# A change to a kernel

A Trainium2 kernel in raw Bass. Each change is traced through the code before it is run; then its result is given, and at the end why.

## The kernel

This version passes the check below. Parts that the changes do not touch are left out, as marked.

~~~python
from contextlib import ExitStack, contextmanager
import itertools
import numpy as np
import concourse.bass as bass
from concourse import mybir
def build_program(nc, t, out):
    f32, i32 = mybir.dt.float32, mybir.dt.int32
    ALU, ACT, AX = mybir.AluOpType, mybir.ActivationFunctionType, mybir.AxisListType
    ds = bass.ds
    P = 128
    N, D = t["x"].shape
    E, ED = t["edge_attr_16"].shape
    LAYERS = t["L1_gnn_W1"].shape[0]
    HEADS, DK = t["L0_gnn_rel_att"].shape[:2]
    J = 4
    CHUNK = J * P
    CHUNKS = -(-E // CHUNK)
    EP = CHUNKS * CHUNK
    WINDOWS = -(-N // P)
    NP = WINDOWS * P
    PAD_DST = NP - 1
    assert PAD_DST >= N
    STEPS = CHUNKS + WINDOWS - 1
    LAST = STEPS
    assert STEPS % 2 == 0 and CHUNKS % 4 == 0 and WINDOWS % 2 == 1
    RING = 7
    GROUP = 7
    assert CHUNKS % RING == 0 and WINDOWS % GROUP == 0
    FLAT = EP // P
    FH = J * HEADS
    AGGW = D + HEADS + 1
    COLS = D + HEADS + 1
# ... lines 33 to 44 left out
    N_STEP = LAST + 1
    N_AGG = LAST + 1
    ctx = ExitStack()
    with ctx:
        def sb(name, shape, dt=f32):
            return ctx.enter_context(nc.sbuf_tensor(name, shape, dt))
        def pb(name, shape, dt=f32):
            return ctx.enter_context(nc.psum_tensor(name, shape, dt))
        def sem(name):
# ... lines 54 to 60 stand in the diff
        kv_d = dram("kv_rows", (NP, 2 * D))
        tab_d = dram("node_rows", (2, NP, D))
        v_d = dram("value_rows_by_edge", (CHUNKS, P, J * D))
        score_d = dram("scores_by_edge", (EP * HEADS,))
        weight_d = dram("weights_by_edge", (EP * HEADS,))
        attr_sorted_d = dram("edge_attr_sorted", (EP, ED))
        gate_d = dram("gates_by_edge", (CHUNKS, P, J * D))
        words_d = dram("step_words_by_field", (5, 2 * P), i32)
        away_d = dram("distances_by_step", (2 * P, CHUNK))
# ... lines 70 to 77 left out
        scan_a = q_res[:, :, :].rearrange("p w d -> p (w d)")[:, 0:FLAT * HEADS]
        scan_b = sums[:, 0:FLAT * HEADS]
        rows = sb("rows", [P, RING * J * COLS])
# ... lines 81 to 83 left out
        ring = slots_of(rows[:, :])
        dst_rows = rows[:, 0:RING * CHUNK].rearrange("p (s e) -> p s e", s=RING)
        vals = rows[:, :].rearrange("p (s j k) -> p s j k", s=RING, j=J)
# ... lines 87 to 94 left out
        sum_words = early[0:1, 0:TURNS_ * SUM_WORDS].bitcast(i32).rearrange("a (i n) -> a i n", n=SUM_WORDS)
        row_words = early[0:1, TURNS_ * SUM_WORDS:TURNS_ * (SUM_WORDS + ROW_WORDS)].bitcast(i32)\
# ... lines 97 to 115 left out
        dst_flat = nodes[:, 2 * GROUP_WORDS:2 * GROUP_WORDS + FLAT]
# ... lines 117 to 119 left out
        part = sb("part", [P, 2, FH])
        group_nmr = sb("group_nmr", [P, GROUP])
# ... lines 122 to 131 stand in the diff
        same_next = dst_words[:, FLAT:2 * FLAT]
        from_left = dst_words[:, 2 * FLAT:3 * FLAT]
        from_right = dst_words[:, 3 * FLAT:4 * FLAT]
        sort_mine = rows[:, 0:FLAT]
# ... lines 136 to 142 stand in the diff
        edge_nb = sb("edge_nb", [P, 2])
        iota_f = sb("iota_f", [P, P])
# ... lines 145 to 148 left out
        last_i = early[0:1, 2 * CHUNKS:3 * CHUNKS].bitcast(i32)
        last_step = early[0:1, 3 * CHUNKS:4 * CHUNKS]
        free_at = sb("free_at", [1, CHUNKS], i32)
# ... lines 152 to 157 left out
        div_i = sb("div_i", [P, WINDOWS], i32)
        table_f = sb("table_f", [P, 3, 2])
        pos_f = sb("pos_f", [P, 3, 2])
        tabi = sb("tabi", [P, 2], i32)
        word = sb("word", [P, 5, 2], i32)
        chunk_of = sb("chunk_of", [P, 2], i32)
# ... lines 164 to 170 stand in the diff
        dinv = sb("dinv", [P, WINDOWS])
        group_stats = sb("group_stats", [P, GROUP, 6])
# ... lines 173 to 195 left out
        zeros = sb("zeros", [P, (EP - E) * ED // P])
# ... lines 197 to 209 left out
        consts_made = sem("consts_made")
        padded = sem("padded")
        padded_stored = sem("padded_stored")
# ... lines 213 to 257 left out
        sources_moved = sem("sources_moved")
        edges_moved = sem("edges_moved")
# ... lines 260 to 265 stand in the diff
        spilled = [sem(f"spilled{r}") for r in range(RING)]
        dst_row_landed = [sem(f"dst_row_landed{r}") for r in range(RING)]
# ... lines 268 to 277 left out
        segsum_ready = sem("segsum_ready")
# ... lines 279 to 284 left out
        gates_added = sem("gates_added")
# ... lines 286 to 313 left out
        L1_PASS = 2
        CONV_PASS = L1_PASS + LAYERS
        LIN_PASS = CONV_PASS + 2
        GATE_TURNS = CHUNKS // UNROLL
        assert CHUNKS % UNROLL == 0 and UNROLL % 2 == 0 and GATE_TURNS < LAST // UNROLL
        sum_no = lambda k: k - 1
        WORD_LOADS = 11
        N_ODD = LAST + 3
        onehot_no = lambda k, s: k * N_ONEHOT + s + (1 if isinstance(k, int) and k == 0 else N_ODD - N_ONEHOT + 1)\
            + (2 * (k - CONV_PASS) if isinstance(k, int) and k > CONV_PASS else 0)
        GROUPS = WINDOWS // GROUP
        def wait_alone(eng, name, semaphore, value):
            eng.wait_ge(semaphore, value).then_inc(waits_alone[name], 1)
        def one_before(value, count):
            return nc.s_assert_within(value - 1, 0, count - 2, skip_runtime_bounds_check_because="it is inside an If of value != 0")
        class Chain:
            def __init__(self, eng, semaphore, base=0):
                self.eng, self.sem, self.base, self.n = eng, semaphore, base, 0
            def __call__(self, ins, alone=False):
                ins.then_inc(self.sem, 1)
                self.n += 1
                if alone:
# ... lines 336 to 339 left out
        class StepRow:
            def __init__(self, rows, at):
                self.rows, self.at = rows, at
            def get(self, field, most, step=0):
                shift, mask = field
                value = (self.rows[self.at + step] >> shift) & mask
                return nc.s_assert_within(value, 0, most, skip_runtime_bounds_check_because="the table holds no more")
            def ends(self, step):
                return (self.rows[self.at + step] >> END_[0]) != 0
        def each_step(eng, name, body, after=None, buffers=2, behind=None, turns=(0, LAST // UNROLL)):
# ... lines 350 to 353 left out
            def make_turn(i):
                rows_, regs = load_rows(i * UNROLL)
                for n in range(UNROLL):
                    body(i * UNROLL + (n + 1), (n + 1) % buffers, i * (UNROLL // 2) + (n + 1) // 2, StepRow(rows_, n + 1 + BEFORE))
                    if behind is not None and n + 1 in behind:
                        turn_ = StepRow(rows_, UNROLL + BEFORE)
                        with eng.If(turn_.ends(-1 - UNROLL)):
                            behind[n + 1](turn_.get(GROUP_, GROUPS - 1, -1 - UNROLL))
                if after is not None:
                    after(i * UNROLL + UNROLL, StepRow(rows_, UNROLL + BEFORE))
                for r in regs:
                    eng.free_register(r)
# ... lines 366 to 371 left out
            if end - begin == 1:
                make_turn(begin)
            else:
                with engine_loop(eng, begin, end) as i:
                    make_turn(i)
        def engine_loop(eng, first, end):
            return eng.Fori(first, end)
        def each_turn(eng, name, table, columns, body, turns=(0, LAST // UNROLL)):
            def make_turn(i):
                regs = [eng.alloc_register(f"{name}_word{n}_{next(load_no)}") for n in range(columns.stop - columns.start)]
                eng.load(regs, table[0:1, ds(i, 1), columns].rearrange("a i n -> a (i n)"))
                body(i, [eng.snap(r, donate=True) for r in regs])
                for r in regs:
                    eng.free_register(r)
            begin, end = turns
            if end - begin == 1:
                make_turn(begin)
            else:
                with engine_loop(eng, begin, end) as i:
                    make_turn(i)
# ... lines 392 to 399 left out
        def up_to(value, most):
            return nc.s_assert_within(value, 0, most, skip_runtime_bounds_check_because="the table holds no more")
# ... lines 402 to 424 left out
        def is_first(s):
            return isinstance(s, int) and s == 0
        def if_unsorted(eng, name):
# ... lines 428 to 430 left out
            return eng.If(eng.snap(flag, min_val=0, max_val=EP) != 0)
        ATTR_SPLIT = next(q for q in range(128, 0, -1) if E % q == 0 and q % 16 == 0) if E % 16 == 0 else 1
        full = (E // FLAT)
        rest = E - full * FLAT
# ... lines 435 to 460 left out
        @block.sync
# ... lines 462 to 468 stand in the diff
                sp.dma_start(tile_[full:full + 1, 0:rest], t[name][full * FLAT:E].rearrange("(p i) -> p i", p=1))\
                    .then_inc(dst_loaded, 16)
            whole = (N // P) * P
            sp.dma_start(x_res[:, 0:N // P, :], t["x"][0:whole, :].rearrange("(w p) d -> p w d", p=P))\
# ... lines 473 to 480 stand in the diff
                sp.dma_start(dst, src).then_inc(params_loaded, 16)
            sp.wait_ge(padded_stored, 32)
            sp.wait_ge(consts_made, 3)
            flat_rows = dst_d.rearrange("(p i) -> p i", p=P)
            sp.dma_start(edge_nb[1:P, 0:1], flat_rows[0:P - 1, FLAT - 1:FLAT]).then_inc(nb_loaded, 16)
            sp.dma_start(edge_nb[0:P - 1, 1:2], flat_rows[1:P, 0:1]).then_inc(nb_loaded, 16)
            with if_unsorted(sp, "sp"):
                sp.wait_ge(attr_padded, 32)
                with sp.Fori(0, FLAT) as i:
                    wait_alone(sp, "sp", batches_moved, i + 1)
                    sp.dma_start(sort_attr, attr_d.rearrange("(p i) k -> p i k", p=P)[:, ds(i, 1), :]
# ... lines 492 to 498 stand in the diff
                sp.dma_start(edge_nb[1:P, 0:1], flat_rows[0:P - 1, FLAT - 1:FLAT]).then_inc(sort_reloaded, 16)
                sp.dma_start(edge_nb[0:P - 1, 1:2], flat_rows[1:P, 0:1]).then_inc(sort_reloaded, 16)
                sp.wait_ge(sort_reloaded, 64)
            sp.dma_start(last_f[0:1, :], dst_d.rearrange("(a c i) -> a c i", a=1, i=CHUNK)[:, :, CHUNK - 1])\
# ... lines 503 to 518 left out
            dst_by_chunk = dst_d.rearrange("(c a i) -> c a i", a=1, i=CHUNK)
# ... lines 520 to 522 left out
                sp.dma_start(by_chunk(score_d)[:, ds(turn * RING, RING), :], score[:, ds(turn * RING, RING), :])\
                    .then_inc(scores_stored, 16)
# ... lines 525 to 542 stand in the diff
                            .then_inc(dst_row_landed[r], 16)
                    if kind == "edges":
                        sp.dma_start(gates[:, r, :, :], gate_d[ds(c, 1)].rearrange("c p (j d) -> p (c j) d", d=D))\
                            .then_inc(gates_landed[r], 16)
                    if kind == "values":
# ... lines 548 to 552 left out
                def spill(c, r, turn):
                    wait_alone(sp, "sp", rows_landed[r], (turn + 1) * (16 * J))
                    sp.dma_start(v_d[ds(c, 1)].rearrange("c p (j d) -> p (c j) d", d=D),
                                 kv_rows[:, r, :, D:2 * D]).then_inc(spilled[r], 16)
                def follow(turn, r):
# ... lines 558 to 571 stand in the diff
                    fill(r, r)
                    if kind == "scores" and r >= 1:
                        tell_dst_row(r - 1, 0)
                    if kind == "scores" and r >= SPILL_LAG:
# ... lines 576 to 582 stand in the diff
                        if kind == "scores":
                            wait_alone(sp, "sp", read_sem, freed[early + r])
                            sp.wait_ge(spilled[r], turn * 16).then_inc(slot_free, 1)
                        elif gathers:
                            sp.wait_ge(read_sem, freed[early + r] + read_base).then_inc(slot_free, 1)
                        else:
                            wait_alone(sp, "sp", read_sem, freed[early + r] + read_base)
                        fill(turn * RING + r, r)
                        if kind == "values" and r == 0 and more:
                            load_weights(turn + 1, 1 - half)
                        if kind == "scores":
                            follow(turn, r)
                            if r == 1 and early:
# ... lines 596 to 610 stand in the diff
                        spill((TURNS - 1) * RING + r, r, TURNS - 1)
            def load_words():
# ... lines 613 to 630 left out
            chunk_pass(0, "scores", products_made, 0, also=load_words)
            for r in range(RING):
                sp.wait_ge(spilled[r], 16 * (CHUNKS // RING))
            sp.wait_ge(score_added, N_STEP)
            store_scores(TURNS - 2)
            store_scores(TURNS - 1)
# ... lines 637 to 647 left out
            def load_weights(turn, half):
                sp.dma_start(score[:, ds(turn * RING, RING), :], by_chunk(weight_d)[:, ds(turn * RING, RING), :])\
                    .then_inc(weights_loaded[half], 16)
            load_weights(0, 0)
            chunk_pass(1, "values", segsum_ready, 0, also=lambda: load_weights(1, 1))
            def layer_loads(l):
                one = lambda a: a[ds(l, 1)]
                sp.dma_start(w1[:, :], one(t["L1_gnn_W1"]).rearrange("l a b -> (l a) b")).then_inc(layer_weights, 16)
                sp.dma_start(w2[:, :], one(t["L1_gnn_W2"]).rearrange("l a b -> (l a) b")).then_inc(layer_weights, 16)
                sp.dma_start(b1_col[:, :], one(t["L1_gnn_b1"]).rearrange("l a -> a l")).then_inc(layer_weights, 16)
                for n, name in enumerate(("L1_gnn_b2", "L1_gnn_gamma", "L1_gnn_beta")):
# ... lines 659 to 675 stand in the diff
                           allow_small_or_imprecise_dtypes=True)
            nc.gpsimd.iota(node_id[:, :], [[P, WINDOWS + 1]], base=0, channel_multiplier=1,
# ... lines 678 to 689 left out
            nc.gpsimd.memset(ident[:, :], 0.0).then_inc(consts_made, 1)
            pool.wait_ge(consts_made, 2)
            nc.gpsimd.affine_select(out=ident[:, :], in_=ident[:, :], compare_op=ALU.not_equal, fill=1.0,
                                    base=0, pattern=[[-1, P]], channel_multiplier=1).then_inc(consts_made, 1)
            with if_unsorted(pool, "pool"):
                pool.sem_inc(batches_moved, 1)
# ... lines 696 to 712 stand in the diff
                pairs_before = 0 if first else (k - 1) * (CHUNKS // (2 * RING))
                gates_before = (k - L1_PASS) * (CHUNKS // RING)
                def tell_rows(r, turn):
                    if gated:
                        wait_alone(pool, "pool", gates_landed[r], (gates_before + turn + 1) * 16)
                    pool.wait_ge(rows_landed[r], (before + turn + 1) * (16 * J)).then_inc(rows_ready, 1)
                def body(c, n, pair):
                    half, r = divmod(n, RING)
                    turn = pair * 2 + half
                    if r == 0:
                        pool.wait_ge(idx_loaded[half], (pairs_before + pair + 1) * 16)
                    wait_alone(pool, "pool", slot_free, before * RING + c + 1)
# ... lines 725 to 731 stand in the diff
                        elif j == J - 2 and not is_first(c):
                            tell_rows((r - 1) % RING, turn if r >= 1 else turn - 1)
                each_chunk(pool, 2 * RING, body)
                for r in range(RING - 2 if first else RING - 1, RING):
                    tell_rows(r, CHUNKS // RING - 1)
# ... lines 737 to 740 left out
            gather_pass(0, kv_d)
# ... lines 742 to 744 left out
            for g in range(2):
                pool.indirect_dma_start(away_rows[:, g, :], None, dst_d.rearrange("(c e) -> c e", e=CHUNK),
                                        bass.IndirectOffsetOnAxis(ap=chunk_of[:, g:g + 1], axis=0)).then_inc(away_fetched, 16)
            wait_alone(pool, "pool", weights_loaded[0], 16)
            nc.gpsimd.memset(vals[:, :, :, D + HEADS:COLS], 1.0).then_inc(ones_set, 1)
            def weigh(c, n, pair):
                half, r = divmod(n, RING)
                if r == 0:
                    wait_alone(pool, "pool", weights_loaded[half], (pair + 1) * 16)
                wait_alone(pool, "pool", values_landed[r], (pair * 2 + half + 1) * 16)
# ... lines 755 to 760 left out
                        .to_broadcast([P, J, HEADS, DK]),
                    op=ALU.mult).then_inc(weighted, 1)
# ... lines 763 to 772 stand in the diff
            pe.wait_ge(consts_made, 3)
            pe.wait_ge(order_counted, 1)
            nc.tensor.matmul(ps_mm[1][:, 0:1], ones_row[:, :], sort_small[:, 0:1], start=True, stop=True)\
                .then_inc(order_summed, 1)
            with if_unsorted(pe, "pe"):
                pe.wait_ge(sort_tri_made, 1)
                with pe.Fori(0, NP) as i:
                    wait_alone(pe, "pe", sort_counted, i + 1)
                    nc.tensor.matmul(ps_mm[1][:, 0:1], sort_tri, sort_run[:, FLAT - 1:FLAT], start=True, stop=True)
                    nc.tensor.matmul(ps_mm[1][:, 1:2], ones_row[:, :], sort_run[:, FLAT - 1:FLAT], start=True, stop=True)\
# ... lines 783 to 795 left out
            def project(w, u):
                pe.wait_ge(h0t_ready, w + 1)
                if not (isinstance(w, int) and w < 2):
# ... lines 799 to 801 left out
            def turn_h0(w, u, turn):
                pe.wait_ge(h0_ready, w + 1)
                if not (isinstance(w, int) and w < 2):
# ... lines 805 to 822 left out
            def spread_with_gates(s, u, turn, row):
# ... lines 824 to 830 left out
                if isinstance(s, int) and s == CHUNKS:
# ... lines 832 to 873 left out
            def sum_weighted(slot, u, marked_by, marked):
                pe.wait_ge(marked_by, marked)
                for j in range(J):
                    last = nc.tensor.matmul(seg_four[u][:, 0:COLS], onehots[:, u, j, :], chunk_words(rows, slot, j * COLS, COLS),
                                            start=j == 0, stop=j == J - 1)
                last.then_inc(segsum_ready, 1)
            def attend_steps(i, words):
                marked = [pe.compute_val(i * UNROLL + (N_ONEHOT + 1 + n)) for n in range(1, UNROLL + 1)]
                with clamped(pe, words[5:5 + UNROLL], 1, CHUNKS) as counts:
                    for n in range(1, UNROLL + 1):
                        slot = up_to(words[n - 1], (RING - 1) * SLOT)
                        pe.wait_ge(weighted, counts[n - 1])
                        for j in range(J):
                            pe.lower_ap(chunk_words(rows, slot, j * COLS, COLS))
                        sum_weighted(slot, n % 4, onehot_ready, marked[n - 1])
                        part = {1: attend_turn, 2: attend_sum}.get(n)
# ... lines 890 to 898 left out
            with pe.Fori(0, LAYERS) as l:
# ... lines 900 to 913 left out
                def add_gates(slot, u, marked):
# ... lines 915 to 921 left out
                    last.then_inc(gates_added, 1)
                def sum_messages(u, told):
# ... lines 924 to 927 left out
                    last.then_inc(segsum_ready, 1)
# ... lines 929 to 939 left out
                def layer_steps(i, words, more):
# ... lines 941 to 945 left out
                    for n in range(1, UNROLL + 1):
# ... lines 947 to 953 left out
                        part = {1: layer_turn, 2: layer_hidden, 3: layer_sum}.get(n)
# ... lines 955 to 961 left out
            for i_conv in range(3):
# ... lines 963 to 980 left out
                def sum_rows(slot, u, marked):
# ... lines 982 to 985 left out
                    last.then_inc(segsum_ready, 1)
                pe.wait_ge(rows_ready, n_conv * CHUNKS + 1)
                sum_rows(0, 0, onehot_no(k, 0))
                def conv_steps(i, words):
# ... lines 990 to 992 left out
                    for n in range(1, UNROLL + 1):
# ... lines 994 to 998 left out
                        part = parts.get(n)
# ... lines 1000 to 1007 left out
        def _(act):
            act.sem_inc(node_t_ready, 1)
            act.wait_ge(consts_made, 2)
            for dst, src in loads_once()[FIRST_LOADS:]:
                act.dma_start(dst, src).then_inc(params_loaded, 16)
# ... lines 1013 to 1078 left out
            def store_group(n, g, table):
                wait_alone(act, "act", group_done, n * GROUPS + g + 1)
                act.dma_start(tab_d[ds(table, 1), ds(g * (GROUP * P), GROUP * P), :].rearrange("t (w p) d -> p (t w) d", p=P),
# ... lines 1082 to 1084 left out
            def store_out(g):
                act.wait_ge(group_done, sum_no(LIN_PASS) * GROUPS + g + 1)
                if isinstance(g, int) and g == GROUPS - 1:
# ... lines 1088 to 1130 left out
            with act.Fori(0, LAYERS) as l:
# ... lines 1132 to 1140 left out
                add_base = act.snap(l * N_STEP)
                def relu(u, added):
                    act.wait_ge(gates_added, added)
# ... lines 1144 to 1161 left out
            for i in range(3):
                k = CONV_PASS + i
                if i < 2:
                    store = lambda g: store_group(sum_no(k), g, (LAYERS + i + 1) % 2)
# ... lines 1166 to 1168 left out
                with engine_loop(act, 0, GROUPS - 1) as g:
                    copy_group(sum_no(k), g, copies)
                    store(g)
                copy_group(sum_no(k), GROUPS - 1, copies)
                store(GROUPS - 1)
        @block.vector
        def _(dve):
# ... lines 1176 to 1178 left out
            dve.wait_ge(consts_made, 3)
            OPS_ROOT = 13
            def inverse_root(do, y, x, add, v, t):
                do(V.tensor_scalar(v, x, add, None, ALU.add))
                do(V.tensor_single_scalar(t.bitcast(i32), v.bitcast(i32), 1, ALU.arith_shift_right))
                do(V.tensor_scalar(y.bitcast(i32), t.bitcast(i32), -1.0, float(0x5F3759DF), ALU.mult, ALU.add))
                do(V.tensor_scalar(v, v, -0.5, None, ALU.mult))
                for _ in range(3):
                    do(V.tensor_tensor(t, y, y, ALU.mult))
                    do(V.tensor_tensor(t, t, v, ALU.mult))
# ... lines 1189 to 1195 stand in the diff
                V.bn_stats(stats[:, ds(w, 1), :].rearrange("p w d -> p (w d)"),
                           x_res[:, ds(w, 1), :].rearrange("p w d -> p (w d)")).then_inc(stats_made, 1)
            dve.wait_ge(stats_made, WINDOWS)
            for w in range(WINDOWS):
                V.bn_aggr(mv[:, w, :], stats[:, w, :]).then_inc(stats_made, 1)
# ... lines 1201 to 1207 stand in the diff
            chain(V.tensor_reduce(sort_small[:, 0:1], sort_run, AX.X, ALU.add))
            dve.sem_inc(order_counted, 1)
            dve.wait_ge(order_summed, 1)
            V.tensor_copy(unsorted[:, :], ps_mm[1][0:1, 0:1]).then_inc(order_known, 1)
            with if_unsorted(dve, "dve"):
                node, below, ahead = sort_small[:, 1:2], sort_small[:, 2:3], sort_small[:, 3:4]
                own = Chain(dve, sort_chain)
                own(V.tensor_scalar(sort_tri, iota_f[:, :], node_id[:, 0:1], None, ALU.is_gt))
# ... lines 1216 to 1222 stand in the diff
                    own(V.tensor_tensor_scan(sort_run, sort_mine, zero_col[:, :].to_broadcast([P, FLAT]), 0.0,
                                             ALU.add, ALU.add), alone=True)
                    dve.sem_inc(sort_counted, 1)
                    wait_alone(dve, "dve", sort_summed, i + 1)
                    own(V.tensor_tensor(ahead, below, ps_mm[1][:, 0:1], ALU.add), alone=True)
                    own(V.tensor_tensor(below, below, ps_mm[1][:, 1:2], ALU.add), alone=True)
                    own(V.scalar_tensor_tensor(sort_run, sort_run, ahead, sort_mine, ALU.add, ALU.mult), alone=True)
                    own(V.tensor_tensor(sort_pos, sort_pos, sort_run, ALU.add), alone=True)
                    own(V.tensor_scalar(node, node, 1.0, None, ALU.add), alone=True)
                    assert own.n == OPS_NODE
# ... lines 1233 to 1242 stand in the diff
            chain(V.tensor_copy(last_i[:, :], last_f[:, :]))
            chain(V.tensor_single_scalar(last_i[:, :], last_i[:, :], P.bit_length() - 1, ALU.arith_shift_right))
# ... lines 1245 to 1247 left out
            for v, off in enumerate((0, 1, 1 - UNROLL)):
                chain(V.tensor_scalar(sid[:, v, :], step_id[:, :], float(off - BEFORE), None, ALU.add))
# ... lines 1250 to 1254 left out
            chain(V.tensor_scalar(cf[:, :, :], cnt[:, :, :], float(CHUNKS - 1), None, ALU.min))
            chain(V.tensor_tensor(wf[:, :, :], sid[:, :, :], cf[:, :, :], ALU.subtract))
            chain(V.tensor_scalar(wf[:, :, :], wf[:, :, :], float(WINDOWS), 0.0, ALU.min, ALU.max))
            def divide(x, by, quotient, remainder):
                assert all((n * (65536 // by + 1)) >> 16 == n // by for n in range(256))
                whole_i, whole = div_i[0:x.shape[0], 0:x.shape[1]], div[0:x.shape[0], 0:x.shape[1]]
                chain(V.tensor_scalar(whole_i, x, float(65536 // by + 1), None, ALU.mult))
# ... lines 1262 to 1265 left out
                chain(V.scalar_tensor_tensor(remainder, whole, -float(by), x, ALU.mult, ALU.add))
# ... lines 1267 to 1271 left out
            V.tensor_scalar(word[:, SUM_, :], wf[:, 0, :], float(AGGW), None, ALU.mult)
            V.tensor_scalar(word[:, SLOTS_, :], slot_f, float(SLOT), None, ALU.mult)
# ... lines 1274 to 1276 left out
            V.tensor_scalar(base_of[:, :], wf[:, 0, :], float(P), None, ALU.mult)
            V.tensor_copy(word[:, ENDED_, :], group_f).then_inc(words_made, 1)
            dve.wait_ge(words_made, 1)
            chain(V.scalar_tensor_tensor(end_f, end_f, float(1 << END_[0] - GROUP_[0]), group_f, ALU.mult, ALU.add))
            chain(V.scalar_tensor_tensor(end_f, end_f, float(1 << GROUP_[0] - WIN_[0]), wf[:, 0, :], ALU.mult, ALU.add))
            chain(V.scalar_tensor_tensor(end_f, end_f, float(1 << WIN_[0] - SLOT_[0]), slot_f, ALU.mult, ALU.add))
            chain(V.scalar_tensor_tensor(tabi[:, :], end_f, float(1 << SLOT_[0]), cf[:, 0, :], ALU.mult, ALU.add))
            dve.sem_inc(table_made, 1)
            dve.wait_ge(params_loaded, 16 * len(loads_once()))
            chain(V.tensor_scalar(pri[:, :], pri[:, :], float(DK) ** -0.5, None, ALU.mult))
# ... lines 1287 to 1300 left out
            def keep_qkv(w, b, turn):
                u = b % 2
                dve.wait_ge(qkv_ready, w + 1)
                if not (isinstance(turn, int) and turn == 0):
# ... lines 1305 to 1320 left out
            def add_scores(count, u, c):
                dve.wait_ge(partial_made, count)
                if not (isinstance(count, int) and count == 1):
                    dve.wait_ge(score_added, count - 1)
                mine = score[:, ds(c, 1), :].rearrange("p c k -> p (c k)")
                V.tensor_tensor(mine, mine, part[:, u, :], ALU.add).then_inc(score_added, 1)
            def score_step(s, u, turn, row):
# ... lines 1328 to 1341 left out
                V.tensor_reduce(part[:, u, :].rearrange("p (j h) -> p j h", j=J), prod.rearrange("p j (h d) -> p j h d", d=DK), AX.X, ALU.add)\
                    .then_inc(partial_made, 1)
            each_step(dve, "dve", score_step)
            add_scores(N_STEP, LAST % 2, CHUNKS - 1)
            dve.wait_ge(score_added, N_STEP)
            dve.wait_ge(nb_loaded, 32)
            chain(V.tensor_tensor(same_prev[:, 1:FLAT], dst_flat[:, 1:FLAT], dst_flat[:, 0:FLAT - 1], ALU.is_equal))
            chain(V.tensor_tensor(same_prev[:, 0:1], dst_flat[:, 0:1], edge_nb[:, 0:1], ALU.is_equal))
            chain(V.tensor_copy(same_next[:, 0:FLAT - 1], same_prev[:, 1:FLAT]))
            chain(V.tensor_tensor(same_next[:, FLAT - 1:FLAT], dst_flat[:, FLAT - 1:FLAT], edge_nb[:, 1:2], ALU.is_equal))
# ... lines 1352 to 1355 left out
            for n, whole in ((1, from_left[:, FLAT - 1:FLAT]), (3, from_right[:, 0:1])):
# ... lines 1357 to 1410 left out
            def sum_pass(k, start, finish, depth, halves=2):
# ... lines 1412 to 1415 left out
                dve.wait_ge(segsum_ready, base)
# ... lines 1417 to 1421 left out
                def steps_of(i, words):
                    upto = [dve.compute_val(i * UNROLL + base + n) for n in range(UNROLL + 2)]
                    for n in range(1, UNROLL + 1):
# ... lines 1425 to 1429 left out
                        dve.wait_ge(segsum_ready, upto[n])
# ... lines 1431 to 1502 left out
            def attend_steps(i, words):
                upto = [dve.compute_val(i * UNROLL + n) for n in range(1, UNROLL + 2)]
                for n in range(1, UNROLL + 1):
# ... lines 1506 to 1510 left out
                    dve.wait_ge(segsum_ready, upto[n - 1])
# ... lines 1512 to 1533 left out
            OPS_LAYER, OPS_RESIDUAL = OPS_STATISTICS + 4, 1 + OPS_NORM + 1
            with dve.Fori(0, LAYERS) as l:
# ... lines 1536 to 1542 left out
                def finish_layer(g):
# ... lines 1544 to 1558 left out
                    with dve.If(l == LAYERS - 1):
                        own = Chain(dve, residual_chain, g * OPS_RESIDUAL)
# ... lines 1561 to 1568 left out
            for i in range(3):
# ... lines 1570 to 1576 left out
                def finish_conv(g):
                    do = Chain(dve, group_chain[2 + i], g * OPS_CONV[i])
                    if i == 2:
                        V.tensor_tensor(of_half(x_res, g, 0), of_half(x_res, g, 0), summed(0), ALU.add)
                        V.tensor_tensor(of_half(x_res, g, 1), of_half(x_res, g, 1), summed(1), ALU.add).then_inc(node_finished, 1)
                        wait_alone(dve, "dve", node_finished, sum_no(k) * GROUPS + g + 2)
                        dve.sem_inc(group_done, 1)
                    else:
# ... lines 1585 to 1594 left out
                        else:
                            do(V.scalar_tensor_tensor(grp(x_res, g), grp(h_res, g), 0.0, grp(x_res, g), ALU.max, ALU.add),
                               alone=True)
# ... lines 1598 to 1619 left out
~~~

## The check

Each version is built for the chip and then run in the instruction-level simulator with its race detector on. The run must end, and the outputs must be finite and agree with the reference within bounds. A version can fail by a data race, a semaphore race, a deadlock, NaN or inf, wrong values, a read of memory that it has not written, or a refusal by the build. The simulator fills memory that was never written with NaN and refuses most reads of bytes that still belong to an earlier tile.

## Change 1, to the kernel above

~~~diff
--- before.py
+++ after.py
@@ -54,7 +54,7 @@
             return ctx.enter_context(nc.semaphore(name))
         def dram(name, shape, dt=f32):
             return nc.dram_tensor(name, shape, dt).ap()
-        src_d = dram("src_padded", (2, EP), i32)
+        src_d = dram("src_padded", (EP,), i32)
         attr_d = dram("edge_attr_padded", (EP, ED))
         dst_d = dram("dst_padded", (EP,))
         steps_d = dram("step_table_rows", (2 * P,), i32)
@@ -122,10 +122,12 @@
         group_rstd = sb("group_rstd", [P, GROUP])
         attr_t = sb("attr_t", [P, 2, P])
         idx = sb("idx", [P, 2, RING, J], i32)
+        idx_all = sb("idx_all", [P, CHUNKS * J], i32)
+        stats = idx_all[:, 0:WINDOWS * 6].bitcast(f32).rearrange("p (w k) -> p w k", k=6)
         ea_in = sb("ea_in", [P, 2, J * ED])
         agg_words = sums[:, :]
         int_flat = agg_words[:, 0:FLAT].bitcast(i32)
-        src_flat = agg_words[:, FLAT:3 * FLAT].bitcast(i32).rearrange("p (t i) -> p t i", t=2)
+        src_flat = agg_words[:, FLAT:2 * FLAT].bitcast(i32)
         cmp = agg_words[:, 3 * FLAT:3 * FLAT + CHUNKS]
         dst_words = rows[:, :]
         same_prev = dst_words[:, 0:FLAT]
@@ -136,7 +138,7 @@
         sort_run = rows[:, FLAT:2 * FLAT]
         sort_pos = rows[:, 2 * FLAT:3 * FLAT]
         sort_tri = msg[:, 0, 0, 0:P]
-        sort_src, sort_idx, sort_dst = idx[:, 0, 1, :], idx[:, 0, 0, :], part[:, 0, 0:1]
+        sort_src, sort_idx, sort_dst = idx[:, 0, 1, 0:1], idx[:, 0, 0, 0:1], part[:, 0, 0:1]
         sort_attr = ea_in[:, 0, 0:ED]
         sort_small = sb("sort_small", [P, 4])
         unsorted = sb("unsorted", [1, 1], i32)
@@ -164,7 +166,6 @@
         base_of = sb("base_of", [P, 2])
         steps = sb("steps", [1, 2 * P], i32)
         ones_row = sb("ones_row", [P, P])
-        stats = sb("stats", [P, WINDOWS, 6])
         mv = sb("mv", [P, WINDOWS, 2])
         rstd = sb("rstd", [P, WINDOWS])
         nmr = sb("nmr", [P, WINDOWS])
@@ -260,6 +261,7 @@
         batches_moved = sem("batches_moved")
         sort_reloaded = sem("sort_reloaded")
         idx_loaded = [sem("idx_loaded0"), sem("idx_loaded1")]
+        all_loaded = [sem("all_loaded0"), sem("all_loaded1")]
         rows_landed = [sem(f"rows_landed{r}") for r in range(RING)]
         gates_landed = [sem(f"gates_landed{r}") for r in range(RING)]
         values_landed = [sem(f"values_landed{r}") for r in range(RING)]
@@ -462,7 +464,7 @@
         def _(sp):
             sp.wait_ge(consts_made, 1)
             even = full - full % 16
-            for tile_, name in ((int_flat[:, :], "dst"), (src_flat[:, 0, :], "src")):
+            for tile_, name in ((int_flat[:, :], "dst"), (src_flat[:, :], "src")):
                 for a, b in ((0, even), (even, full)):
                     sp.dma_start(tile_[a:b, :], t[name][a * FLAT:b * FLAT].rearrange("(p i) -> p i", p=b - a))\
                         .then_inc(dst_loaded, 16)
@@ -473,8 +475,8 @@
                 .then_inc(x_loaded, 16)
             sp.wait_ge(cleared, 1)
             sp.dma_start(x_res[0:N - whole, N // P, :], t["x"][whole:N, :]).then_inc(x_loaded, 16)
-            sp.wait_ge(padded, 2)
-            sp.dma_start(src_d.rearrange("t (p i) -> p t i", p=P), src_flat[:, :, :]).then_inc(padded_stored, 16)
+            sp.wait_ge(padded, 1)
+            sp.dma_start(src_d.rearrange("(p i) -> p i", p=P), src_flat[:, :]).then_inc(padded_stored, 16)
             sp.dma_start(dst_d.rearrange("(p i) -> p i", p=P), dst_flat[:, :]).then_inc(padded_stored, 16)
             sp.wait_ge(consts_made, 2)
             for dst, src in loads_once()[:FIRST_LOADS]:
@@ -492,7 +494,7 @@
                                  .rearrange("p i k -> p (i k)")).then_inc(sort_attr_loaded, 16)
                 sp.wait_ge(sort_attr_loaded, 16 * FLAT)
                 sp.wait_ge(edges_moved, 32 * FLAT)
-                sp.wait_ge(sources_moved, 32 * FLAT)
+                sp.wait_ge(sources_moved, 16 * FLAT)
                 sp.dma_start(attr_d.rearrange("(q r) k -> q (r k)", q=P), attr_sorted_d.rearrange("(q r) k -> q (r k)", q=P))\
                     .then_inc(sort_reloaded, 16)
                 sp.dma_start(dst_flat[:, :], flat_rows).then_inc(sort_reloaded, 16)
@@ -525,18 +527,23 @@
             TURNS = CHUNKS // RING
             SPILL_LAG = 4
             assert LAST + 1 <= 255 and TURNS % 2 == 0 and TURNS >= 6 and 1 <= SPILL_LAG < RING
-            idx_by_turn = src_d.rearrange("t (g c p j) -> t g p c j", c=RING, p=P, j=J)
+            idx_by_turn = src_d.rearrange("(g c p j) -> g p c j", c=RING, p=P, j=J)
             def load_free(first, count):
                 regs = [sp.alloc_register(f"free_at{i}_{next(load_no)}") for i in range(count)]
                 sp.load(regs, free_at[0:1, ds(first, count)])
                 return [sp.snap(r, donate=True) & 255 for r in regs], regs
-            def chunk_pass(k, kind, read_sem, read_base, table=0, also=None):
+            def chunk_pass(k, kind, read_sem, read_base, also=None):
                 gathers = kind != "values"
                 before = 0 if kind == "scores" else (k - 1) * TURNS
                 gates_before = (k - L1_PASS) * TURNS
-                def load_idx(turn, half):
-                    sp.dma_start(idx[:, half, :, :], idx_by_turn[ds(table, 1), ds(turn, 1)].rearrange("t g p c j -> p (t g c) j"))\
+                def load_idx(turn, half, pair):
+                    if kind == "scores":
+                        wait_alone(sp, "sp", all_loaded[half], (pair + 1) * 16)
+                    sp.dma_start(idx[:, half, :, :].rearrange("p c j -> p (c j)"), idx_all[:, ds(turn * (RING * J), RING * J)])\
                         .then_inc(idx_loaded[half], 16)
+                def load_all(turn, half):
+                    sp.dma_start(idx_all[:, ds(turn * (RING * J), RING * J)].rearrange("p (c j) -> p c j", j=J),
+                                 idx_by_turn[ds(turn, 1)].rearrange("g p c j -> p (g c) j")).then_inc(all_loaded[half], 16)
                 def fill(c, r):
                     if kind == "scores":
                         sp.dma_start(dst_rows[:, r, :], dst_by_chunk[ds(c, 1), 0, :].broadcast_to([P, CHUNK]))\
@@ -558,14 +565,19 @@
                     tell_dst_row((r - 1) % RING, turn if r >= 1 else turn - 1)
                     back = r >= SPILL_LAG
                     spill(turn * RING + (r - SPILL_LAG), (r - SPILL_LAG) % RING, turn if back else turn - 1)
+                if kind == "scores":
+                    for turn in range(2):
+                        load_all(turn, turn)
                 if gathers:
-                    load_idx(0, 0)
+                    load_idx(0, 0, 0)
                 if kind in ("edges", "rows"):
                     wait_alone(sp, "sp", group_stored, (k - 1) * (16 * GROUPS))
                     wait_alone(sp, "sp", segsum_ready, N_STEP * sum_no(k))
                 wait_alone(sp, "sp", read_sem, read_base)
                 if gathers:
-                    load_idx(1, 1)
+                    load_idx(1, 1, 0)
+                if kind == "scores":
+                    load_all(2, 0)
                 for r in range(RING):
                     if gathers:
                         sp.sem_inc(slot_free, 1)
@@ -576,7 +588,7 @@
                         spill(r - SPILL_LAG, r - SPILL_LAG, 0)
                 if also is not None:
                     also()
-                def make_turn(turn, half, more=True):
+                def make_turn(turn, half, pair, more=True):
                     early = 0 if isinstance(turn, int) and turn == 1 else 1
                     freed, regs = load_free(turn * RING - (RING + early), RING + early)
                     for r in range(RING):
@@ -596,15 +608,17 @@
                                 wait_alone(sp, "sp", score_added, freed[0])
                                 store_scores(turn - 2)
                     if gathers and more:
-                        load_idx(turn + 1, 1 - half)
+                        if kind == "scores" and not (isinstance(turn, int) and turn + 2 >= TURNS):
+                            load_all(turn + 2, half)
+                        load_idx(turn + 1, 1 - half, pair + half)
                     for reg in regs:
                         sp.free_register(reg)
-                make_turn(1, 1)
+                make_turn(1, 1, 0)
                 with engine_loop(sp, 0, TURNS // 2 - 2) as i:
-                    make_turn(i * 2 + 2, 0)
-                    make_turn(i * 2 + 3, 1)
-                make_turn(TURNS - 2, 0)
-                make_turn(TURNS - 1, 1, more=False)
+                    make_turn(i * 2 + 2, 0, i + 1)
+                    make_turn(i * 2 + 3, 1, i + 1)
+                make_turn(TURNS - 2, 0, TURNS // 2 - 1)
+                make_turn(TURNS - 1, 1, TURNS // 2 - 1, more=False)
                 if kind == "scores":
                     tell_dst_row(RING - 1, TURNS - 1)
                     for r in range(RING - SPILL_LAG, RING):
@@ -659,17 +673,17 @@
                     sp.dma_start(b2_row[:, n, :], one(t[name]).broadcast_to([P, D])).then_inc(layer_weights, 16)
             with sp.Fori(0, LAYERS) as l:
                 k = l + L1_PASS
-                chunk_pass(k, "edges", gates_added, l * N_STEP, l & 1, also=lambda: layer_loads(l))
+                chunk_pass(k, "edges", gates_added, l * N_STEP, also=lambda: layer_loads(l))
             sp.wait_ge(gates_added, LAYERS * N_STEP)
             for n in range(3):
                 k = CONV_PASS + n
-                chunk_pass(k, "rows", segsum_ready, N_STEP * sum_no(k), (LAYERS + n) % 2)
+                chunk_pass(k, "rows", segsum_ready, N_STEP * sum_no(k))
             sp.wait_ge(out_stored, 16 * (GROUPS + 1))
         @block.gpsimd
         def _(pool):
             nc.gpsimd.memset(int_flat[:, :], PAD_DST)
             nc.gpsimd.memset(zeros[:, :], 0.0)
-            nc.gpsimd.memset(src_flat[:, :, :], 0).then_inc(consts_made, 1)
+            nc.gpsimd.memset(src_flat[:, :], 0).then_inc(consts_made, 1)
             nc.gpsimd.memset(x_res[:, N // P:WINDOWS, :], 0.0).then_inc(cleared, 1)
             nc.gpsimd.memset(edge_nb[:, :], -1.0)
             nc.gpsimd.iota(iota_f[:, :], [[1, P]], base=0, channel_multiplier=0,
@@ -696,17 +710,16 @@
                 with pool.Fori(0, FLAT) as i:
                     wait_alone(pool, "pool", sort_ready, i + 1)
                     wait_alone(pool, "pool", sort_attr_loaded, (i + 1) * 16)
-                    place = lambda n: bass.IndirectOffsetOnAxis(ap=sort_idx[:, n:n + 1], axis=0)
-                    sources = src_d.rearrange("t (e a) -> (t e) a", a=1)
-                    for n in range(2):
-                        pool.indirect_dma_start(sources, place(n), sort_src[:, n:n + 1], None).then_inc(sources_moved, 16)
-                    pool.indirect_dma_start(dst_d.rearrange("(e a) -> e a", a=1), place(0), sort_dst, None)\
+                    place = bass.IndirectOffsetOnAxis(ap=sort_idx, axis=0)
+                    pool.indirect_dma_start(src_d.rearrange("(e a) -> e a", a=1), place, sort_src, None)\
+                        .then_inc(sources_moved, 16)
+                    pool.indirect_dma_start(dst_d.rearrange("(e a) -> e a", a=1), place, sort_dst, None)\
                         .then_inc(edges_moved, 16)
-                    pool.indirect_dma_start(attr_sorted_d, place(0), sort_attr, None).then_inc(edges_moved, 16)
-                    wait_alone(pool, "pool", sources_moved, (i + 1) * 32)
+                    pool.indirect_dma_start(attr_sorted_d, place, sort_attr, None).then_inc(edges_moved, 16)
+                    wait_alone(pool, "pool", sources_moved, (i + 1) * 16)
                     wait_alone(pool, "pool", edges_moved, (i + 1) * 32)
                     pool.sem_inc(batches_moved, 1)
-            def gather_pass(k, table, gated=False):
+            def gather_pass(k, table, part_=0, gated=False):
                 first = isinstance(k, int) and k == 0
                 target = kv_rows if first else ring
                 before = 0 if first else (k - 1) * (CHUNKS // RING)
@@ -725,7 +738,8 @@
                     for j in range(J):
                         pool.indirect_dma_start(
                             target[:, r, j, :], None, table,
-                            bass.IndirectOffsetOnAxis(ap=idx[:, half, r, j:j + 1], axis=0)).then_inc(rows_landed[r], 16)
+                            bass.IndirectOffsetOnAxis(ap=idx[:, half, r, j:j + 1], axis=0),
+                            element_offset=part_ * (NP * D)).then_inc(rows_landed[r], 16)
                         if first:
                             if j == 0 and not (isinstance(c, int) and c < 2):
                                 tell_rows((r - 2) % RING, turn if r >= 2 else turn - 1)
@@ -763,10 +777,11 @@
             each_chunk(pool, 2 * RING, weigh)
             pool.wait_ge(weighted, CHUNKS)
             tables = tab_d.rearrange("t n d -> (t n) d")
-            with pool.Fori(0, LAYERS) as l:
-                gather_pass(l + L1_PASS, tables, gated=True)
+            with pool.Fori(0, LAYERS // 2) as two:
+                for n in range(2):
+                    gather_pass(two * 2 + (L1_PASS + n), tables, n, gated=True)
             for n in range(3):
-                gather_pass(CONV_PASS + n, tables)
+                gather_pass(CONV_PASS + n, tables, (LAYERS + n) % 2)
         @block.tensor
         def _(pe):
             pe.sem_inc(node_turned, 1)
@@ -1189,7 +1204,6 @@
                     do(V.scalar_tensor_tensor(y, t, 1.5, y, ALU.add, ALU.mult))
             dve.wait_ge(dst_loaded, 96)
             V.tensor_copy(dst_flat[:, :], int_flat[:, :]).then_inc(padded, 1)
-            V.tensor_scalar(src_flat[:, 1, :], src_flat[:, 0, :], float(NP), None, ALU.add).then_inc(padded, 1)
             dve.wait_ge(cleared, 1)
             dve.wait_ge(x_loaded, 32)
             with dve.Fori(0, WINDOWS) as w:
@@ -1201,7 +1215,7 @@
             dve.wait_ge(stats_made, 2 * WINDOWS)
             inverse_root(chain, rstd[:, :], mv[:, :, 1], EPS, root_all[:, 0, :], root_all[:, 1, :])
             V.scalar_tensor_tensor(nmr[:, :], mv[:, :, 0], -1.0, rstd[:, :], ALU.mult, ALU.mult).then_inc(ln_ready, 1)
-            dve.wait_ge(padded, 2)
+            dve.wait_ge(padded, 1)
             dve.wait_ge(nb_loaded, 32)
             chain(V.tensor_tensor(sort_run[:, 1:FLAT], dst_flat[:, 0:FLAT - 1], dst_flat[:, 1:FLAT], ALU.is_gt))
             chain(V.tensor_tensor(sort_run[:, 0:1], edge_nb[:, 0:1], dst_flat[:, 0:1], ALU.is_gt))
@@ -1216,7 +1230,7 @@
                 own(V.memset(sort_small[:, :], 0.0))
                 own(V.memset(sort_pos, -1.0))
                 dve.sem_inc(sort_tri_made, 1)
-                OPS_NODE, OPS_MOVE, began = 7, 4, own.n
+                OPS_NODE, OPS_MOVE, began = 7, 3, own.n
                 with dve.Fori(0, NP) as i:
                     own = Chain(dve, sort_chain, i * OPS_NODE + began)
                     own(V.tensor_scalar(sort_mine, dst_flat[:, :], node, None, ALU.is_equal), alone=True)
@@ -1233,10 +1247,9 @@
                 with dve.Fori(0, FLAT) as i:
                     wait_alone(dve, "dve", batches_moved, i + 1)
                     own = Chain(dve, sort_chain, i * OPS_MOVE + (began + NP * OPS_NODE))
-                    own(V.tensor_copy(sort_src[:, 0:2], src_flat[:, :, ds(i, 1)].rearrange("p t i -> p (t i)")), alone=True)
+                    own(V.tensor_copy(sort_src, src_flat[:, ds(i, 1)]), alone=True)
                     own(V.tensor_copy(sort_dst, dst_flat[:, ds(i, 1)]), alone=True)
-                    own(V.tensor_copy(sort_idx[:, 0:1], sort_pos[:, ds(i, 1)]), alone=True)
-                    own(V.tensor_scalar(sort_idx[:, 1:2], sort_pos[:, ds(i, 1)], float(EP), None, ALU.add), alone=True)
+                    own(V.tensor_copy(sort_idx, sort_pos[:, ds(i, 1)]), alone=True)
                     assert own.n == OPS_MOVE
                     dve.sem_inc(sort_ready, 1)
             dve.wait_ge(lasts_loaded, 16)
~~~

### Trace

1. The diff in order:
 - `src_d` shrinks from (2, EP) to (EP,).
 - `idx_all` [P, CHUNKS*J] i32 is new, `stats` becomes an fp32 view of its first WINDOWS*6 words, and the separate `stats` goes. `src_flat` becomes one FLAT.
 - `sort_src` and `sort_idx` become [P, 1].
 - Two semaphores, `all_loaded0/1`, are added.
 - SP stores one source copy, waits `padded` for 1 and waits `sources_moved` for 16*FLAT.
 - `load_idx` copies from `idx_all` into `idx`. `load_all` fills `idx_all` in the scores pass. `make_turn` takes `pair`. The `table` argument goes.
 - Pool clears one source half, scatters one source column, and gathers with `element_offset=part_ * (NP * D)`. The layer loop becomes LAYERS // 2 trips of two passes.
 - DVE drops the `+NP` and `+EP` operations. OPS_MOVE goes from 4 to 3.

2. Source staging. Pool clears `src_flat` and increments `consts_made`; SP waits 1, then loads with `dst_loaded`. There are two names with two DMAs each, plus the remainder, so the 96 is unchanged. DVE waits 96, then its copy to `dst_flat` increments `padded`. Does SP's store of `src_flat` still follow the source loads, now that the DVE operation on it is gone? The increment comes from an instruction after `dve.wait_ge(dst_loaded, 96)`, and that count covers the source DMAs. SP waits `padded` 1, so the order carries over. One increment remains and both printed waits ask for 1. `padded_stored` still gets two increments of 16 against the wait of 32.

3. Sort branch. Per batch, Pool issues one source scatter (+16) and two others (+32); the waits are (i+1)*16 and (i+1)*32, and SP's final wait is 16*FLAT. DVE issues three `own` copies, so `assert own.n == OPS_MOVE` holds at 3, and the base i*3 + (began + NP*7) is consistent. Trip 0 writes `idx[:, 0, 1, 0:1]` and `idx[:, 0, 0, 0:1]`; trip 1 waits `batches_moved` 2, which Pool gives only after its DMAs landed. Closed.

4. `stats` inside `idx_all`: can `load_all(0, 0)` overwrite statistics still being read? DVE writes them with `bn_stats`, reads them with `bn_aggr`, then runs `dve.wait_ge(stats_made, 2 * WINDOWS)`. Only later does its copy into `unsorted` increment `order_known`. SP passes `with if_unsorted(sp, "sp")` before the scores pass. The lines 428 to 430 inside it are left out, but the branch needs the value in `unsorted`; moreover SP afterwards waits on loops and tables from DVE. In the unsorted case `batches_moved` also depends on DVE being past that point. The statistics are therefore dead when `load_all` is reached.

5. Does the view fit? It needs WINDOWS*6 <= CHUNKS*4. The sizes are not printed. The allocation change is 4*(4*CHUNKS - 6*WINDOWS) bytes; with CHUNKS+WINDOWS bounded by 255, it stays at a few KiB at most, and a total cannot be formed. The first word of each partition is 4-byte aligned, so the fp32 view is legal for VectorE.

6. `load_all` counts against waits. Start: turns 0 and 1 are issued, giving `all_loaded[0]`=16 and `[1]`=16. `load_idx(0,0,0)` waits [0] for 16; `load_idx(1,1,0)` waits [1] for 16; only then is `load_all(2,0)` issued. The Trainium skill's DMA page warns that two DMAs in flight on one semaphore can fill an intermediate count. Does that arise here? Turn 2's DMA is issued after the wait for turn 0 passed, so no.
 - Turn 1 (half 1, pair 0): `load_all(3,1)`, then `load_idx(2,0,1)` waits [0] for 32, from turns 0 and 2.
 - Turn 2 (half 0, pair 1): `load_all(4,0)`, then `load_idx(3,1,1)` waits [1] for 32, from 1 and 3.
 - Turn 3 (half 1, pair 1): `load_all(5,1)`, then `load_idx(4,0,2)` waits [0] for 48, from 0, 2 and 4.

 In each case the later DMA on a half is issued after the earlier one's wait.

7. Last trips. The loop ends at turn TURNS-3, with `load_all(TURNS-1, 1)` and a wait on [0] for (TURNS//2)*16, from the TURNS/2 even turns. Turn TURNS-2 is an int with turn+2 >= TURNS, so no load; its `load_idx(TURNS-1, 1, TURNS//2-1)` waits [1] for (TURNS//2)*16, from TURNS/2 odd turns. The last turn has `more=False`. Every load is waited for by SP, so later passes may read `idx_all` with no further wait.

8. The copy into `idx`. Each is [P, 28] i32 to [P, 28] i32, SBUF to SBUF on an SP queue: no cast, with partitions in dim 0. Column turn*28 + c*4 + j of `idx_all` receives element (c, p, j), which is what `idx[:, half, c, j]` held before. The points where `idx` halves are rewritten, and the `idx_loaded` increments, stay in place, so Pool's waits (pairs_before + pair + 1)*16 still meet one DMA each. `load_all` reads `src_d` after `padded_stored` 32 and, when sorted, after `sources_moved`.

9. Gather addresses. Formerly table 1 used src+NP; row src+NP starts at (src+NP)*D. Now the row is src and the offset is NP*D elements: the same address. Parities: layer l = two*2+n used l & 1, which is n. The conv passes keep (LAYERS+n)%2. For k=0 and part 0 the offset is 0 on `kv_d`. Whether the builder accepts `element_offset` with this whole table view is not on the page; its arithmetic stays in bounds, since the largest row NP-1 plus NP is under 2*NP.

10. Pool's layer loop. `two*2 + (L1_PASS+n)` gives 2, 3, then 4, 5, matching SP's `l + L1_PASS` for an even LAYERS. Would an odd LAYERS starve SP? Yes, one pass would be missing, but LAYERS is not printed and no line shows it odd. Register use grows by an inlined second body; the loops inside it are sequential.

11. Slot and row semaphores. `before`, `pairs_before` and `gates_before` derive from k as before, so `slot_free` and `rows_landed` counts continue without a gap: the wait before*RING + c + 1 at k=3 follows k=2 by CHUNKS.

12. Forecast. The riskiest new access is `load_all` over the bytes of `stats`; `dve.wait_ge(stats_made, 2 * WINDOWS)` ahead of `order_known` closes it. What is left open is an odd LAYERS, the view's fit, and the builder's handling of the offset, none shown to fail. A pass is the likely result.

Verdict before the run: it passes the check (chance of passing: 82 in 100).

### Result

The version passed the check. It also gave the right result on a Trainium2 chip.

## Why change 1 passed

A near version deadlocked:

~~~text
DeadlockException: Deadlock detected!
simulate(): machine quiescent with 10 timeline(s) still parked — deadlock:
  The program has branches, so an instruction said to be still to come may never run.
  Core 0: DVE is stuck at I-9657 (EventSemaphore, just before kernel.py:1220): padded (Sem102) is 1 and must be >= 2. Everything found on this core that adds to it has run; DVE I-9555 (TensorCopy, kernel.py:1206) is the last in program order.
  Core 0: PE is stuck at I-7022 (Matmult, kernel.py:790): order_counted (Sem147) is 0 and must be >= 1. DVE I-9664 (EventSemaphore, just before kernel.py:1225) would add 1, but comes 4 instructions after I-9657, where DVE is stuck.
[cut]
~~~

From that version to this one:

~~~diff
--- before.py
+++ after.py
@@ -1216,5 +1216,5 @@
             inverse_root(chain, rstd[:, :], mv[:, :, 1], EPS, root_all[:, 0, :], root_all[:, 1, :])
             V.scalar_tensor_tensor(nmr[:, :], mv[:, :, 0], -1.0, rstd[:, :], ALU.mult, ALU.mult).then_inc(ln_ready, 1)
-            dve.wait_ge(padded, 2)
+            dve.wait_ge(padded, 1)
             dve.wait_ge(nb_loaded, 32)
             chain(V.tensor_tensor(sort_run[:, 1:FLAT], dst_flat[:, 0:FLAT - 1], dst_flat[:, 1:FLAT], ALU.is_gt))
~~~

The change removes one of the two increments of `padded`: the `V.tensor_scalar(src_flat[:, 1, :], ...)` that made the second source copy. The remaining one is on `V.tensor_copy(dst_flat[:, :], int_flat[:, :]).then_inc(padded, 1)`. Both waiters must therefore drop to 1: SP before its two padded stores, and DVE before the order test. The line that keeps DVE running is `dve.wait_ge(padded, 1)`.

The near version differs only in that line, which still asked for 2. Its message says `padded` is 1, must be at least 2, and every instruction found that adds to it has run, the TensorCopy being the last. DVE stops, so `dve.sem_inc(order_counted, 1)`, 4 instructions later, never runs, and PE's Matmult on `order_counted` is parked.

Value 1 is also enough for the data. DVE passes `dve.wait_ge(dst_loaded, 96)` before the copy, so SP's wait on `padded` covers the six loads, those of `src_flat` included. The rule, from the code and the message, is that a wait cannot exceed the sum of increments that can reach it.

The other risky reuse, `stats` inside `idx_all`, is ordered by `dve.wait_ge(stats_made, 2 * WINDOWS)` ahead of `order_known`. That rests partly on the left-out body of `if_unsorted`.

The trace in hindsight. The forecast was right. Step 2 decided it: one increment of `padded` remains and both printed waits ask for 1, which is exactly where the near version hung. The recount agrees: six loads give 96; the `all_loaded` waits run 16, 32, 48 and end at (TURNS//2)*16 on each half; three `own` copies match `OPS_MOVE`.

Step 4 rested partly on the left-out lines of `if_unsorted`. Steps 5, 9 and 10 left open the size of the view, the builder's handling of `element_offset`, and an odd LAYERS. The pass settles them for the checked shapes, and the right result on the chip agrees. Whether the checked input took the unsorted branch of step 3 is not shown.

To carry over. When a change deletes an instruction that carries a `then_inc`, list every wait on that semaphore on every engine and compare each value with the increments that remain. Check too that the remaining increment still follows the data the deleted one vouched for.
